# A change to a kernel

A Trainium2 kernel in Tile for eight cores. Each change is traced through the code before it is run; then its result is given, and at the end why.

## The inputs

From the reference program:

~~~python
kernel_name = 'mk_conv_seq_d1_conv_nhwc192_r4_ff4c45'
~~~

The reference program's inputs, by name, type and shape, before any split over the cores:

~~~text
x: bfloat16 [16, 56, 56, 48]
L0_conv_norm1_g: bfloat16 [48]
L0_conv_norm1_b: bfloat16 [48]
L0_conv_qkv_w: bfloat16 [48, 144]
L0_conv_qkv_b: bfloat16 [144]
L0_conv_rpb_table: bfloat16 [169, 6]
L0_conv_proj_w: bfloat16 [48, 48]
L0_conv_proj_b: bfloat16 [48]
L0_conv_norm2_g: bfloat16 [48]
L0_conv_norm2_b: bfloat16 [48]
L0_conv_fc1_w: bfloat16 [48, 192]
L0_conv_fc1_b: bfloat16 [192]
L0_conv_fc2_w: bfloat16 [192, 48]
L0_conv_fc2_b: bfloat16 [48]
~~~

## The kernel

This version passes the check below.

~~~python
from contextlib import ExitStack
import ml_dtypes
import numpy as np
import concourse.bass as bass
import concourse.tile as tile
from concourse import mybir
from concourse.kernels.custom_comms.operand import get_peer_info
from concourse.libnrt import PhysicalAddress, logical_to_physical_core_id
BF = mybir.dt.bfloat16
F32 = mybir.dt.float32
OP = mybir.AluOpType
AF = mybir.ActivationFunctionType
AX = mybir.AxisListType
ET = mybir.EngineType
SCALE = 8 ** -0.5
EPS = 1e-5
NCH = 4
NK = 3
GUARD = 2.0 ** 60
def input_shard_spec():
    return {"x": (("core_a", "core_b", "hbm"), None, None, None)}
def _constants():
    c = {}
    c["ident"] = np.eye(128)
    bm = np.zeros((128, 96))
    bm[0:48, 0:48] = 1
    bm[48:96, 48:96] = 1
    c["bm"] = bm
    mk = np.zeros((128, 3, 49))
    for kp in range(49):
        k = 48 - kp
        kj, ki = divmod(k, 7)
        for q in range(49):
            qj, qi = divmod(q, 7)
            r = (ki >= 4) != (qi >= 4)
            cc = (kj >= 4) != (qj >= 4)
            mk[kp, 0, q] = -100.0 if r else 0
            mk[kp, 1, q] = -100.0 if cc else 0
            mk[kp, 2, q] = -100.0 if (r or cc) else 0
    c["mask"] = mk.reshape(128, 147)
    ones = np.zeros((128, 6, 32))
    for h in range(6):
        ones[0:49, h, h] = 1
        ones[64:113, h, 6 + h] = 1
    ones[0:49, 0, 12:] = 1
    c["ones"] = ones.reshape(128, 192)
    rep = np.zeros((128, 128))
    for col in range(96):
        rep[96 + col // 48 * 6 + col % 48 // 8, col] = 1
    c["rep"] = rep
    off, cols, parts = {}, 0, []
    for n, a in c.items():
        off[n] = (cols, a.shape[1])
        cols += a.shape[1]
        parts.append(a)
    k6 = np.zeros((49, 128))
    for k in range(49):
        k6[48 - k, k] = 1
        k6[48 - k, 64 + k] = 1
    bf = ml_dtypes.bfloat16
    return np.concatenate(parts, 1).astype(bf), off, np.tile(k6, (1, 48)).astype(bf)
def _pieces(ch):
    upper = {0: [], 1: [(0, 11)], 2: [(11, 10)], 3: [(21, 7)]}[ch]
    out = []
    for h, segs in ((0, [(7 * ch, 7)]), (1, upper)):
        for t0, n in segs:
            cc = (h * 28 + t0 + 17) % 56
            out.append((h * 56, 53, 3, t0, cc, n))
            out.append((h * 56 + 53, 3, 0, t0, cc, n))
    return out
def kernel(tc, ins, outs):
    nc = tc.nc
    out = outs[0]
    x_d = ins["x"]
    g = {k[len("L0_conv_"):]: v for k, v in ins.items() if k != "x"}
    cst_np, off, k6_np = _constants()
    cst_d = nc.inline_tensor(cst_np, name="cst")
    k6_d = nc.inline_tensor(k6_np, name="k6c")
    V, S, P, T = nc.vector, nc.scalar, nc.gpsimd, nc.tensor
    def dap(t, offset, ap):
        full = t[tuple(slice(None) for _ in t.shape)]
        return bass.AP(tensor=full.tensor, offset=offset, ap=ap)
    def after(inst, prev, why):
        tc.add_manual_dep(inst.ins, prev.ins.name, mybir.DependencyInfo(mybir.DependencyClass.NoSync, mybir.DependencyReason.DATA), reason=why)
    with ExitStack() as es:
        cp = es.enter_context(tc.sbuf_pool(name="cp", bufs=1))
        wk = es.enter_context(tc.sbuf_pool(name="wk", bufs=2))
        ps_s = es.enter_context(tc.psum_pool(name="ps_s", bufs=2))
        ps_a = es.enter_context(tc.psum_pool(name="ps_a", bufs=1))
        ps_g = es.enter_context(tc.psum_pool(name="ps_g", bufs=3))
        es.enter_context(tc.manual_schedule())
        xall = cp.tile([112, 2, 28, 48], BF, name="xall")
        def load_x(eng, t0, n, h):
            c0 = (h * 28 + t0 + 17) % 56
            for p0, np_, r0 in ((h * 56, 53, 3), (h * 56 + 53, 3, 0)):
                eng.dma_start(
                    out=xall[p0 : p0 + np_, :, t0 : t0 + n, :],
                    in_=x_d[:, r0 : r0 + np_, c0 : c0 + n, :].rearrange("b r t c -> r b t c"),
                )
        U32 = mybir.dt.uint32
        S.preload_act_table_set("natural_log_exp_and_others")
        load_x(nc.sync, 0, 7, 0)
        load_x(nc.scalar, 0, 7, 1)
        cst = cp.tile([128, cst_np.shape[1]], BF, name="cst_s")
        C = {n: cst[:, o : o + w] for n, (o, w) in off.items()}
        vrow = cp.tile([1, 768], BF, name="vrow")
        vo = {}
        vpos = 0
        def vload(eng, name, n, src):
            nonlocal vpos
            vo[name] = vrow[0:1, vpos : vpos + n]
            eng.dma_start(out=vo[name], in_=src)
            vpos += n
        rpw = cp.tile([7, 13, 42], BF, name="rpw")
        qkvw = cp.tile([96, 144], BF, name="qkvw")
        rpb = cp.tile([49, 7, 42], BF, name="rpb")
        w0 = rpw[:, 0:7, :].rearrange("p s c -> p (s c)")
        K6 = [cp.tile([128, 6144], BF, name=f"k6_{i}") for i in range(NK)]
        projw = cp.tile([96, 48], BF, name="projw")
        fc1w = cp.tile([96, 192], BF, name="fc1w")
        fc2w = cp.tile([128, 2, 48], BF, name="fc2w")
        def k6_init(i):
            nc.sync.dma_start(out=K6[i][0:49, :], in_=k6_d[:, :])
        vload(nc.scalar, "n1g", 96, dap(g["norm1_g"], 0, [[0, 2], [1, 48]]))
        nc.sync.dma_start(out=qkvw[:], in_=dap(g["qkv_w"], 0, [[0, 2], [144, 48], [1, 144]]))
        nc.sync.dma_start(out=cst[:], in_=cst_d[:, :])
        nc.sync.dma_start(out=rpw[:], in_=dap(g["rpb_table"], 0, [[6, 7], [78, 13], [1, 42]]))
        vload(nc.sync, "n1b", 96, dap(g["norm1_b"], 0, [[0, 2], [1, 48]]))
        vload(nc.sync, "qkvb", 144, g["qkv_b"][:].unsqueeze(0))
        vo["qb"], vo["vb"] = vo["qkvb"][:, 0:48], vo["qkvb"][:, 96:144]
        nc.sync.dma_start(out=rpb[:], in_=bass.AP(tensor=w0.tensor, offset=w0.offset, ap=[list(w0.ap[0]), [42, 7], [1, 294]]))
        P.memset(K6[0][:].bitcast(U32), 0)
        k6_init(0)
        load_x(nc.sync, 7, 7, 0)
        load_x(nc.sync, 7, 4, 1)
        load_x(nc.sync, 11, 17, 1)
        X1A = cp.tile([112, NCH, 7, 2, 48], BF, name="x1")
        b2bc = cp.tile([112, 48], BF, name="b2bc")
        X1 = [X1A[:, ch] for ch in range(NCH)]
        load_x(nc.sync, 14, 14, 0)
        def late_loads():
            vload(nc.sync, "n2g", 96, dap(g["norm2_g"], 0, [[0, 2], [1, 48]]))
            vload(nc.sync, "n2b", 48, g["norm2_b"][:].unsqueeze(0))
            vload(nc.sync, "pb", 48, g["proj_b"][:].unsqueeze(0))
            vload(nc.sync, "f1", 192, g["fc1_b"][:].unsqueeze(0))
            nc.sync.dma_start(out=projw[:], in_=dap(g["proj_w"], 0, [[0, 2], [48, 48], [1, 48]]))
            nc.sync.dma_start(out=fc1w[:], in_=dap(g["fc1_w"], 0, [[0, 2], [192, 48], [1, 192]]))
        def later_loads():
            nc.sync.dma_start(out=fc2w[:, 0, :], in_=g["fc2_w"][0:128, :])
            nc.sync.dma_start(out=fc2w[:, 1, :], in_=dap(g["fc2_w"], 128 * 48, [[0, 2], [48, 64], [1, 48]]))
            nc.sync.dma_start(out=b2bc[:], in_=dap(g["fc2_b"], 0, [[0, 112], [1, 48]]))
        one = cp.tile([1, 1], BF, name="one")
        V.memset(one[:], 1.0)
        mhalf = cp.tile([112, 14], F32, name="mhalf")
        V.memset(mhalf[:], -0.5)
        scal = cp.tile([96, 2], F32, name="scal")
        guard = cp.tile([128, 16], F32, name="guard")
        gthr = cp.tile([128, 16], F32, name="gthr")
        V.memset(gthr[:, 0:15], GUARD)
        V.memset(gthr[:, 15:16], 0.5)
        gmin = cp.tile([128, 2], BF, name="gmin")
        V.memset(gmin[0:96, 0:1], 0.0)
        V.memset(gmin[:, 1:2], 1.0)
        bad = cp.tile([1, 1], mybir.dt.int32, name="bad")
        U32 = mybir.dt.uint32
        Q6, Q6f, VB, Z2 = [], [], [], []
        for i in range(2):
            Z2.append(cp.tile([96, 8, 2, 64], BF, name=f"z2_{i}"))
        for i in range(3):
            VB.append(cp.tile([128, 8, 6, 128], BF, name=f"vb_{i}"))
        for i in range(3):
            Q6f.append(cp.tile([128, 2352], BF, name=f"q6_{i}"))
            Q6.append(Q6f[i][:].rearrange("p (h w k) -> p h w k", h=6, w=8))
        V.memset(VB[0][:].bitcast(U32), 0)
        S.memzero(Q6f[0][64:128, :].bitcast(F32))
        S.memzero(Q6f[1][64:128, :].bitcast(F32))
        P.memset(Z2[0][:].bitcast(U32), 0)
        P.memset(Z2[1][:].bitcast(U32), 0)
        P.memset(K6[1][:].bitcast(U32), 0)
        P.memset(K6[2][:].bitcast(U32), 0)
        RST = []
        for i in range(2):
            rst = cp.tile([128, 392], BF, name=f"rst{i}")
            P.memset(rst[0:96, :].bitcast(U32), 0)
            RST.append(rst)
        P.memset(VB[1][:].bitcast(U32), 0)
        hTs = [cp.tile([128, 784], BF, name=f"hT{ch}") for ch in range(NCH)]
        OT = [cp.tile([128, 784], BF, name=f"ot_{ch}") for ch in range(NCH)]
        def pool_late(i):
            if i == 0:
                P.memset(Q6f[2][64:128, :].bitcast(U32), 0)
            elif i == 1:
                P.memset(VB[2][:].bitcast(U32), 0)
            else:
                for ot in OT:
                    P.memset(ot[96:128, :], 1.0)
                for hT in hTs:
                    P.memset(hT[96:128, :].bitcast(U32), 0)
        bm3 = C["bm"][0:96, :].rearrange("p (a c) -> p a c", a=2)
        def stats(src, shape, sq_eng, act_rstd, s1=None, s1_out=None):
            sh = list(shape)
            n = int(np.prod(sh[1:]))
            names = "abcd"[: len(sh) - 1]
            flat = lambda ap: ap.rearrange(f"p {' '.join(names)} -> p ({' '.join(names)})") if len(sh) > 2 else ap
            r2 = wk.tile(sh + [2], BF, name="r2", tag=f"r2{n}", bufs=3)
            sq = wk.tile(sh + [48], F32, name="sq", tag=f"sq{n}", bufs=1)
            if sq_eng == "act":
                S.activation(out=sq[:], in_=src, func=AF.Square)
            else:
                (V if sq_eng == "dve" else P).tensor_tensor(out=sq[:], in0=src, in1=src, op=OP.mult)
            if s1 is None:
                s1 = s1_out
                V.tensor_reduce(out=s1, in_=src, axis=AX.X, op=OP.add)
            yield r2
            s2 = wk.tile(sh, F32, name="s2", tag=f"s2{n}")
            V.tensor_reduce(out=s2[:], in_=sq[:], axis=AX.X, op=OP.add)
            mm = wk.tile(sh, F32, name="mm", tag=f"mm{n}")
            V.tensor_tensor(out=mm[:], in0=s1, in1=s1, op=OP.mult)
            V.scalar_tensor_tensor(out=mm[:], in0=s2[:], scalar=48.0, in1=mm[:], op0=OP.mult, op1=OP.subtract)
            V.tensor_scalar(out=mm[:], in0=mm[:], scalar1=0.0, scalar2=EPS * 2304, op0=OP.max, op1=OP.add)
            rs = wk.tile(sh, F32, name="rs", tag=f"rs{n}")
            r2v = r2[:].rearrange(f"p {' '.join(names)} e -> p ({' '.join(names)}) e")
            if act_rstd:
                yield r2
                S.activation(out=flat(rs[:]), in_=flat(mm[:]), func=AF.Ln, scale=1.0 / 2304)
                S.activation(out=r2v, in_=flat(rs[:]).unsqueeze(2).to_broadcast([sh[0], n, 2]), func=AF.Exp, scale=-0.5)
            else:
                P.tensor_tensor(out=flat(rs[:]), in0=flat(mm[:]), in1=mhalf[:, 0:n], op=OP.pow)
                yield r2
                V.tensor_scalar(out=r2v, in0=flat(rs[:]).unsqueeze(2).to_broadcast([sh[0], n, 2]), scalar1=48.0, scalar2=None, op0=OP.mult)
            yield r2
        S1X = [cp.tile([112, 2, 7], F32, name=f"s1x{ch}") for ch in range(NCH)]
        def stats1(ch, eng):
            return stats(xall[:, :, 7 * ch : 7 * ch + 7, :], [112, 2, 7], eng, True, s1_out=S1X[ch][:])
        def xslice(c0, n):
            return xall[:, :, 7 * c0 : 7 * (c0 + n), :]
        zs, zTs = {}, {}
        def prep_z(ch):
            r2, o = r2s[ch]
            z = zs[ch] = wk.tile([112, 7, 2, 48], BF, name="z")
            for b in range(2):
                V.tensor_tensor(
                    out=z[:, :, b, :].rearrange("p t (c d) -> p t c d", d=2),
                    in0=xall[:, b, 7 * ch : 7 * ch + 7, :].rearrange("p t (c d) -> p t c d", d=2),
                    in1=r2[:, b, o : o + 7].unsqueeze(2).to_broadcast([112, 7, 24, 2]),
                    op=OP.mult,
                )
        r2s = {}
        st0 = stats1(0, "act")
        colf = cp.tile([96, 4], F32, name="colf")
        colb = cp.tile([96, 4], BF, name="colb")
        pc = ps_g.tile([128, 512], F32, name="pc", tag="g")
        T.matmul(pc[0:96, 0:1], vo["n1g"], one[:], start=True, stop=True)
        V.tensor_copy(out=colf[:, 0:1], in_=pc[0:96, 0:1])
        r2s[0] = (next(st0), 0)
        next(st0)
        V.tensor_copy(out=scal[:], in_=C["bm"][0:96, 0:96].rearrange("p (a c) -> p a c", a=2)[:, :, 0])
        wraw = cp.tile([96, 2, 2, 48], BF, name="wraw")
        for a in range(2):
            V.tensor_tensor(
                out=wraw[:, :, a, :].rearrange("p m (d h) -> p m d h", h=6),
                in0=qkvw[:, 0:96].rearrange("p (m h d) -> p m d h", m=2, h=6),
                in1=bm3[:, a, :].rearrange("p (d h) -> p d h", h=6).unsqueeze(1).to_broadcast([96, 2, 8, 6]),
                op=OP.mult,
            )
        wg = cp.tile([96, 240], BF, name="wg")
        V.tensor_scalar(out=wg[:, 0:192], in0=wraw[:].rearrange("p m a c -> p (m a c)"), scalar1=colf[:, 0:1], scalar2=None, op0=OP.mult)
        V.tensor_scalar(out=wg[:, 192:240], in0=qkvw[:, 96:144], scalar1=colf[:, 0:1], scalar2=None, op0=OP.mult)
        next(st0)
        prep_z(0)
        qbr = cp.tile([1, 2, 8, 6], BF, name="qbr")
        V.tensor_copy(out=qbr[:], in_=vo["qb"].rearrange("p (h d) -> p d h", h=6).unsqueeze(1).to_broadcast([1, 2, 8, 6]))
        pw = ps_g.tile([128, 512], F32, name="pw", tag="g")
        T.matmul(pw[0:96, 0:240], C["bm"][0:96, :], wg[:], start=True, stop=True)
        T.matmul(pc[0:96, 1:2], vo["n1b"], one[:], start=True, stop=True)
        V.tensor_copy(out=colb[:, 1:2], in_=pc[0:96, 1:2])
        T.matmul(pw[0:96, 256:257], wraw[:, 0].rearrange("p a c -> p (a c)"), colb[:, 1:2], start=True, stop=False)
        T.matmul(pw[0:96, 256:257], qbr[:].rearrange("p a d h -> p (a d h)"), one[:], start=False, stop=True)
        wc = cp.tile([96, 240], BF, name="wc")
        bqs = cp.tile([96, 1], F32, name="bqs")
        wq, wk_, wv = wc[:, 0:96], wc[:, 96:192], wc[:, 192:240]
        def early2():
            V.scalar_tensor_tensor(out=wc[:], in0=pw[0:96, 0:240], scalar=-1.0 / 48, in1=wg[:], op0=OP.mult, op1=OP.add)
            V.tensor_scalar(out=bqs[:], in0=pw[0:96, 256:257], scalar1=SCALE, scalar2=None, op0=OP.mult)
        bias = cp.tile([49, 4, 6, 49], BF, name="bias")
        def bias_init(v):
            if v == 0:
                V.tensor_copy(out=bias[:, 0].rearrange("p h (j i) -> p h j i", j=7), in_=rpb[:].rearrange("p i (j h) -> p h j i", h=6))
            else:
                mk = C["mask"][0:49, (v - 1) * 49 : v * 49]
                V.tensor_tensor(out=bias[:, v], in0=bias[:, 0], in1=mk.unsqueeze(1).to_broadcast([49, 6, 49]), op=OP.add)
        def q6_init(i, v0, cpy):
            cpy(out=Q6[i][0:49, :, 0:7, :], in_=bias[:, v0].unsqueeze(2).to_broadcast([49, 6, 7, 49]))
            cpy(out=Q6[i][0:49, :, 7, :], in_=bias[:, v0 + 1])
        def vb_init(i):
            V.tensor_copy(out=VB[i][:, :, :, 96:128], in_=C["ones"].rearrange("p (h c) -> p h c", h=6).unsqueeze(1).to_broadcast([128, 8, 6, 32]))
        W = {}
        via = {"dma": nc.sync, "copy": P}
        def setup_late():
            pc = ps_g.tile([128, 512], F32, name="pc2", tag="g")
            T.matmul(pc[0:96, 0:1], vo["n2g"], one[:], start=True, stop=True)
            T.matmul(pc[0:48, 1:2], vo["n2b"], one[:], start=True, stop=True)
            T.matmul(pc[0:48, 2:3], qkvw[0:48, 96:144], colb[0:48, 1:2], start=True, stop=False)
            T.matmul(pc[0:48, 2:3], vo["vb"], one[:], start=False, stop=True)
            V.tensor_copy(out=colf[:, 2:3], in_=pc[0:96, 0:1])
            V.tensor_copy(out=colb[0:48, 2:4], in_=pc[0:48, 1:3])
            yield
            wp2 = W["p"] = cp.tile([128, 98], BF, name="wp2")
            V.memset(wp2[:], 0.0)
            V.tensor_tensor(out=wp2[0:96, 0:96].rearrange("p (a c) -> p a c", a=2), in0=projw[:].unsqueeze(1).to_broadcast([96, 2, 48]), in1=bm3, op=OP.mult)
            wg1 = cp.tile([96, 192], BF, name="wg1")
            V.tensor_scalar(out=wg1[:], in0=fc1w[:], scalar1=colf[:, 2:3], scalar2=None, op0=OP.mult)
            hi = cp.tile([48, 2, 64], BF, name="hi")
            f1b = cp.tile([1, 2, 64], BF, name="f1b")
            V.tensor_copy(out=f1b[:], in_=vo["f1"][:, 128:192].unsqueeze(1).to_broadcast([1, 2, 64]))
            V.tensor_copy(out=hi[:], in_=fc1w[0:48, 128:192].unsqueeze(1).to_broadcast([48, 2, 64]))
            yield
            p3 = ps_g.tile([128, 512], F32, name="p3", tag="g")
            T.matmul(p3[96:97, 256:304], colb[0:48, 3:4], projw[0:48, :], start=True, stop=False)
            T.matmul(p3[96:97, 256:304], one[:], vo["pb"], start=False, stop=True)
            T.matmul(p3[0:96, 0:192], C["bm"][0:96, :], wg1[:], start=True, stop=True)
            T.matmul(p3[:, 200:201], fc1w[0:48, 0:128], colb[0:48, 2:3], start=True, stop=False)
            T.matmul(p3[:, 200:201], vo["f1"][:, 0:128], one[:], start=False, stop=True)
            T.matmul(p3[:, 201:202], hi[:].rearrange("p a c -> p (a c)"), colb[0:48, 2:3], start=True, stop=False)
            T.matmul(p3[:, 201:202], f1b[:].rearrange("p a c -> p (a c)"), one[:], start=False, stop=True)
            V.tensor_copy(out=wp2[96:97, 0:96].rearrange("p (a c) -> p a c", a=2), in_=p3[96:97, 256:304].unsqueeze(1).to_broadcast([1, 2, 48]))
            wc1 = cp.tile([96, 192], BF, name="wc1")
            V.scalar_tensor_tensor(out=wc1[:], in0=p3[0:96, 0:192], scalar=-1.0 / 48, in1=wg1[:], op0=OP.mult, op1=OP.add)
            b1 = W["b1"] = cp.tile([128, 2], F32, name="b1")
            V.tensor_copy(out=b1[:], in_=p3[:, 200:202])
            yield
            wps = cp.tile([128, 2], F32, name="wps")
            V.tensor_reduce(out=wps[:], in_=wp2[:, 0:96].rearrange("p (a c) -> p a c", a=2), axis=AX.X, op=OP.add)
            V.tensor_copy(out=wp2[:, 96:98], in_=wps[:])
            w1 = W["1"] = cp.tile([128, 3, 128], BF, name="w1")
            P.memset(w1[96:128], 0.0)
            for a in range(2):
                V.tensor_scalar(out=w1[0:96, a, :], in0=wc1[:, 0:128], scalar1=scal[:, a : a + 1], scalar2=None, op0=OP.mult)
                V.tensor_scalar(out=w1[0:96, 2, a * 64 : a * 64 + 64], in0=wc1[:, 128:192], scalar1=scal[:, a : a + 1], scalar2=None, op0=OP.mult)
            w2 = W["2"] = cp.tile([128, 3, 96], BF, name="w2")
            P.memset(w2[:], 0.0)
            for a in range(2):
                P.tensor_copy(out=w2[:, a, a * 48 : a * 48 + 48], in_=fc2w[:, 0, :])
                P.tensor_copy(out=w2[a * 64 : a * 64 + 64, 2, a * 48 : a * 48 + 48], in_=fc2w[a * 64 : a * 64 + 64, 1, :])
            yield
        def transposes(z):
            pt = ps_g.tile([96, 7, 112], BF, name="pt", tag="g")
            for t in range(7):
                T.transpose(pt[:, t, :], z[:, t].rearrange("p b c -> p (b c)"), C["ident"][0:112, 0:112])
            return pt
        def prep_t(ch):
            pt = transposes(zs.pop(ch))
            zT = zTs[ch] = wk.tile([96, 784], BF, name="zT")
            V.tensor_copy(out=zT[:].rearrange("p (w t i) -> p t w i", w=16, t=7), in_=pt[:].rearrange("p t (w i) -> p t w i", w=16))
        def bufs(u):
            return K6[u % NK][:].rearrange("p (h w c) -> p h w c", h=6, w=8), Q6[u % 3], VB[u % 3], Z2[u % 2]
        def zt_of(u):
            return zTs[u // 2][:, u % 2 * 392 : u % 2 * 392 + 392]
        def half_k(u):
            k6 = bufs(u)[0]
            pk = ps_g.tile([96, 392], F32, name="pk", tag="g")
            T.matmul(pk[:], wk_, zt_of(u), start=True, stop=True)
            kk = wk.tile([96, 8, 49], BF, name="kk")
            V.tensor_copy(out=kk[:].rearrange("p w k -> p (w k)"), in_=pk[:])
            for a in range(2):
                via["dma"].dma_start(out=k6[49 + 8 * a : 57 + 8 * a, :, :, 64 * a : 64 * a + 49], in_=kk[48 * a : 48 * a + 48, :, :])
        def half_q(u, dma=None):
            q6 = bufs(u)[1]
            pq = ps_g.tile([96, 392], F32, name="pq", tag="g")
            T.matmul(pq[:], wq, zt_of(u), start=True, stop=True)
            qq = wk.tile([96, 392], BF, name="qq")
            S.activation(out=qq[:], in_=pq[:], func=AF.Identity, bias=bqs[:, 0:1], scale=SCALE)
            (dma or via["dma"]).dma_start(out=q6[49:65, :, :, :], in_=qq[:])
        def half_z(u, dma, act=False):
            z2 = bufs(u)[3]
            zt = zt_of(u).rearrange("p (w k) -> p w k", w=8)
            for a in range(2):
                if dma:
                    via["dma"].dma_start(out=z2[48 * a : 48 * a + 48, :, a, 0:49], in_=zt[48 * a : 48 * a + 48])
                elif act:
                    S.activation(out=z2[:, :, a, 0:49], in_=zt, func=AF.Identity, scale=scal[:, a : a + 1])
                else:
                    V.tensor_scalar(out=z2[:, :, a, 0:49], in0=zt, scalar1=scal[:, a : a + 1], scalar2=None, op0=OP.mult)
        def half_v(u):
            vb, z2 = bufs(u)[2:]
            pv = ps_g.tile([128, 8, 48], F32, name="pv", tag="g")
            for w in range(8):
                T.matmul(pv[:, w, :], z2[:, w].rearrange("p a k -> p (a k)"), wv, start=True, stop=True)
            vc = wk.tile([128, 8, 6, 8], BF, name="vc")
            S.copy(out=vc[:].rearrange("p w h d -> p (w h d)"), in_=pv[:].rearrange("p w c -> p (w c)"))
            for a in range(2):
                lo = a * 64
                o = vb[lo : lo + 49].rearrange("p w h c -> p w (h c)")[:, :, a * 48 : a * 48 + 1]
                dst = bass.AP(tensor=o.tensor, offset=o.offset, ap=[list(o.ap[0]), [768, 8], [136, 6], [1, 8]])
                via["copy"].tensor_copy(out=dst, in_=vc[lo : lo + 49])
        ps, avs, osbs = {}, {}, {}
        def scores(G):
            u, gp = divmod(G, 4)
            k6, q6 = bufs(u)[:2]
            s = ps_s.tile([128, 2, 512], F32, name="s")
            for j in range(2):
                w = gp * 2 + j
                for h in range(6):
                    T.matmul(s[:, j, h * 49 : h * 49 + 49], k6[:, h, w, :], q6[:, h, w, :], start=True, stop=True)
            p = ps[G] = wk.tile([128, 2, 294], BF, name="p", tag="big", bufs=7)
            S.activation(out=p[:], in_=s[:, :, 0:294], func=AF.Exp)
        def weigh(G):
            if G < 0:
                return
            u, gp = divmod(G, 4)
            vb = bufs(u)[2]
            if gp == 0:
                avs[u] = ps_a.tile([128, 392], F32, name="av")
            p = ps.pop(G)
            for j in range(2):
                w = gp * 2 + j
                for h in range(6):
                    T.matmul(avs[u][:, w * 49 : w * 49 + 49], vb[:, w, h, :], p[:, j, h * 49 : h * 49 + 49], start=(h == 0), stop=(h == 5))
        def post1(u):
            if u < 0:
                return
            av = avs.pop(u)
            osb = osbs[u] = wk.tile([128, 392], F32, name="osb")
            V.tensor_scalar(out=osb[:], in0=av[:], scalar1=1.0, scalar2=0.0, op0=OP.mult, op1=OP.add, accum_out=guard[:, u : u + 1])
        def post_r(u):
            if u < 0:
                return
            ln = wk.tile([128, 392], F32, name="ln", bufs=1)
            S.activation(out=ln[96:128, :], in_=osbs[u][96:128, :], func=AF.Ln)
            acc = {"accum_out": guard[96:128, 8 + u : 9 + u]} if u < 7 else {}
            S.activation(out=RST[u % 2][96:128, :], in_=ln[96:128, :], func=AF.Exp, scale=-1.0, **acc)
        def post2(u):
            if u < 0:
                return
            ch, n = divmod(u, 2)
            pr = ps_g.tile([128, 392], F32, name="pr", tag="g")
            T.matmul(pr[:], C["rep"], RST[u % 2][:], start=True, stop=True)
            sh = "p (w t i) -> p w t i"
            V.tensor_tensor(
                out=OT[ch][0:96].rearrange("p (t w i) -> p w t i", t=7, w=16)[:, n * 8 : n * 8 + 8],
                in0=osbs.pop(u)[0:96].rearrange(sh, w=8, t=7),
                in1=pr[0:96].rearrange(sh, w=8, t=7),
                op=OP.mult,
            )
        def mlp_a(ch, act_rstd=True, sq_eng="pool", copy=None):
            wp2 = W["p"]
            x1, ot = X1[ch], OT[ch]
            s1 = wk.tile([112, 14], F32, name="s1", tag="s1p")
            def add_s1(s1, t0, nt, sums):
                V.tensor_tensor(
                    out=s1[:, 2 * t0 : 2 * (t0 + nt)].rearrange("p (t b) -> p t b", b=2),
                    in0=sums,
                    in1=S1X[ch][:, :, t0 : t0 + nt].rearrange("p b t -> p t b"),
                    op=OP.add,
                )
            for t0, nt in ((0, 4), (4, 3)):
                p = ps_g.tile([112, nt, 98], F32, name="pp", tag="g")
                for t in range(nt):
                    T.matmul(p[:, t, :], ot[:, (t0 + t) * 112 : (t0 + t) * 112 + 112], wp2[:], start=True, stop=False)
                    T.matmul(p[:, t, 0:96], C["ident"][0:112, 0:112], xall[:, :, 7 * ch + t0 + t, :], start=False, stop=True)
                (copy or S.copy)(out=x1[0:112, t0 : t0 + nt].rearrange("p t b c -> p t (b c)"), in_=p[:, :, 0:96])
                add_s1(s1, t0, nt, p[:, :, 96:98])
            src = x1[0:112].rearrange("p t b c -> p (t b) c")
            st = stats(src, [112, 14], sq_eng, act_rstd, s1=s1[:])
            r2 = next(st)
            yield
            next(st)
            yield
            next(st)
            z = wk.tile([112, 7, 2, 48], BF, name="z")
            V.tensor_tensor(
                out=z[:].rearrange("p t b (c d) -> p (t b) c d", d=2),
                in0=src.rearrange("p g (c d) -> p g c d", d=2),
                in1=r2[:].unsqueeze(2).to_broadcast([112, 14, 24, 2]),
                op=OP.mult,
            )
            yield
            via["copy"].tensor_tensor(out=src, in0=src, in1=b2bc[:].unsqueeze(1).to_broadcast([112, 14, 48]), op=OP.add)
            pt = transposes(z)
            hT = hTs[ch]
            V.tensor_copy(out=hT[0:96, :], in_=pt[:].rearrange("p t c -> p (t c)"))
            yield
        gls = {}
        def mlp_b1(ch, parts=(0, 1, 2), single=False):
            w1, b1, w2 = W["1"], W["b1"], W["2"]
            for a in parts:
                if (ch, a) not in gls:
                    gls[ch, a] = wk.tile([128, 784], BF, name="gl", tag="big", bufs=7)
                gl = gls[ch, a]
                if single:
                    for n, pool in enumerate((ps_a, ps_g)):
                        pf = pool.tile([128, 392], F32, name="av" if n == 0 else "pf", tag="av" if n == 0 else "g")
                        T.matmul(pf[:], w1[:, a, :], hTs[ch][:, n * 392 : n * 392 + 392], start=True, stop=True)
                        S.activation(out=gl[:, n * 392 : n * 392 + 392], in_=pf[:], func=AF.Gelu, bias=b1[:, a // 2 : a // 2 + 1])
                    continue
                pf = ps_s.tile([128, 2, 512], F32, name="s")
                for n in range(2):
                    T.matmul(pf[:, n, 0:392], w1[:, a, :], hTs[ch][:, n * 392 : n * 392 + 392], start=True, stop=True)
                S.activation(out=gl[:].rearrange("p (n c) -> p n c", n=2), in_=pf[:, :, 0:392], func=AF.Gelu, bias=b1[:, a // 2 : a // 2 + 1])
        def mlp_b2(ch, y):
            w1, b1, w2 = W["1"], W["b1"], W["2"]
            x1 = X1[ch]
            gl = [gls.pop((ch, a)) for a in range(3)]
            for t0, nt in ((0, 4), (4, 3)):
                p = ps_g.tile([112, nt, 2, 48], F32, name="py", tag="g")
                for t in range(nt):
                    c = (t0 + t) * 112
                    pf = p[:, t].rearrange("p b c -> p (b c)")
                    for a in range(3):
                        T.matmul(pf, gl[a][:, c : c + 112], w2[:, a, :], start=(a == 0), stop=(a == 2))
                V.tensor_tensor(out=y[:, :, t0 : t0 + nt, :].rearrange("p b t c -> p t b c"), in0=p[:], in1=x1[:, t0 : t0 + nt], op=OP.add)
        ok = cp.tile([128, 16], BF, name="ok")
        def warm(n):
            p = ps_g.tile([128, 512], F32, name="warm", tag="g")
            for _ in range(n):
                T.matmul(p[:], C["ident"], cst[:, 0:512], start=True, stop=True)
        flag_mine = cp.tile([16, 2], BF, name="flag_mine")
        flag_all = cp.tile([16, 8, 2], BF, name="flag_all")
        def guard_flag(osb):
            low = wk.tile([128, 392], BF, name="low", bufs=1)
            V.tensor_scalar(out=low[96:128, :], in0=osb[96:128, :], scalar1=1.0 / GUARD, scalar2=0.0, op0=OP.is_lt, op1=OP.add, accum_out=guard[96:128, 15:16])
            V.tensor_tensor(out=ok[96:128, :], in0=guard[96:128, :], in1=gthr[96:128, :], op=OP.is_le)
            V.tensor_reduce(out=gmin[96:128, 0:1], in_=ok[96:128, :], axis=AX.X, op=OP.min)
        def flag_out():
            pb = ps_g.tile([128, 512], F32, name="pb", tag="g")
            T.matmul(pb[0:16, 0:1], gmin[:, 0:1].to_broadcast([128, 16]), gmin[:, 1:2], start=True, stop=True)
            V.tensor_scalar(out=flag_mine[:], in0=pb[0:16, 0:1].to_broadcast([16, 2]), scalar1=31.5, scalar2=None, op0=OP.is_lt)
            inc = cc.remote_dma_broadcast_einops(flag_all[:], flag_mine[:], remote_sem=cc.sems[2 * NCH], repeat="R p f -> S p R f")
            cc.wait_inc(cc.sems[2 * NCH], inc, acquire=[flag_all[:]])
        def flag_in():
            V.tensor_reduce(out=bad[:], in_=flag_all[0:1, :, 0], axis=AX.X, op=OP.max)
        def safe_attention(u):
            ch, n = divmod(u, 2)
            k6, q6, vb = bufs(u)[:3]
            av = ps_a.tile([128, 392], F32, name="av")
            for w in range(8):
                s = ps_s.tile([128, 2, 512], F32, name="s")
                sv = s[0:49].rearrange("p b (h c) -> p (b h) c", h=4)
                for h in range(6):
                    T.matmul(sv[:, h, :], q6[:, h, w, :], k6[:, h, w, :], start=True, stop=True)
                sc = sv[:, 0:6, :].rearrange("p h (a k) -> p h a k", a=2)[:, :, :, 0:49]
                mx = wk.tile([49, 6, 2], F32, name="mx")
                V.tensor_reduce(out=mx[:], in_=sc, axis=AX.X, op=OP.max)
                V.tensor_scalar(out=mx[:], in0=mx[:], scalar1=-1.0, scalar2=None, op0=OP.mult)
                e = wk.tile([128, 6, 2, 64], BF, name="e", tag="big", bufs=7)
                V.memset(e[:], 0.0)
                sm = wk.tile([49, 6, 2], F32, name="sm")
                for h in range(6):
                    for a in range(2):
                        S.activation(out=e[0:49, h, a, 0:49], in_=sc[:, h, a, :], func=AF.Exp, bias=mx[:, h, a : a + 1], accum_out=sm[:, h, a : a + 1])
                V.reciprocal(out=sm[:], in_=sm[:])
                for h in range(6):
                    for a in range(2):
                        V.tensor_scalar(out=e[0:49, h, a, 0:49], in0=e[0:49, h, a, 0:49], scalar1=sm[:, h, a : a + 1], scalar2=None, op0=OP.mult)
                pt = ps_g.tile([128, 6, 64], BF, name="pe", tag="g")
                for h in range(6):
                    T.transpose(pt[:, h, 0:49], e[0:49, h].rearrange("p a k -> p (a k)"), C["ident"][0:49, 0:49])
                eT = wk.tile([128, 6, 64], BF, name="eT", tag="big", bufs=7)
                V.tensor_copy(out=eT[:, :, 0:49], in_=pt[:, :, 0:49])
                for h in range(6):
                    T.matmul(av[:, w * 49 : w * 49 + 49], vb[:, w, h, :], eT[:, h, 0:49], start=(h == 0), stop=(h == 5))
            sh = "p (w t i) -> p w t i"
            V.tensor_copy(
                out=OT[ch][0:96].rearrange("p (t w i) -> p w t i", t=7, w=16)[:, n * 8 : n * 8 + 8],
                in_=av[0:96].rearrange(sh, w=8, t=7),
            )
        def safe_path():
            via["dma"], via["copy"] = nc.scalar, V
            for ch in range(NCH):
                st = stats1(ch, "act")
                r2s[ch] = (next(st), 0)
                next(st)
                next(st)
                prep_z(ch)
                prep_t(ch)
                for u in (2 * ch, 2 * ch + 1):
                    if u in (3, 6):
                        q6_init(0, 2 if u == 3 else 0, V.tensor_copy)
                    half_k(u)
                    half_q(u)
                    half_z(u, True)
                    half_v(u)
                    safe_attention(u)
                for _ in mlp_a(ch, True, "act"):
                    pass
                mlp_b1(ch)
                mlp_b2(ch, Y[ch])
                send(ch, Y[ch], True)
        ybuf = cp.tile([112, 8, 2, 28, 48], BF, name="ybuf")
        ybuf2 = nc.dram_tensor("ybuf2", [112, 8, 2, 28, 48], BF)
        cc = es.enter_context(tc.collective(replica_groups=[list(range(8))], shared_outs=[ybuf[:, 1:8], ybuf2[:, 1:8], flag_all[:]], sems=2 * NCH + 1))
        def send(ch, y, again=False):
            recv = cc.sems[ch + NCH if again else ch]
            land = ybuf2 if again else ybuf
            cols = slice(7 * ch, 7 * ch + 7)
            for arm in tc.SwitchCoreId([ET.Pool, ET.SP], n=256):
                rank = arm.logical % 8
                base = arm.logical - rank
                dst = PhysicalAddress.from_phys(logical_to_physical_core_id(base, arm.node_id_4), node_id=arm.node_id_4)
                peer = get_peer_info(arm.pa, dst)
                if rank:
                    for b in range(2):
                        cc.remote_dma(land[:, rank, b, cols, :], y[:, b], remote_sem=recv, pid=dst.pnc, routing_id=dst.rid, dma_engine_mask=peer.peer_dma_mask)
                else:
                    if again:
                        nc.sync.dma_start(out=land[:, 0, :, cols, :], in_=y)
                    elif ch == 0:
                        cc.wait_entry_barrier(synchronizes=[ybuf[:, 1:8], ybuf2[:, 1:8]])
                    tot = 0
                    for r in range(1, 8):
                        pa = PhysicalAddress.from_phys(logical_to_physical_core_id(base + r, arm.node_id_4), node_id=arm.node_id_4)
                        tot += bin(get_peer_info(pa, dst).peer_dma_mask).count("1")
                    tot *= 2
                    cc.wait_inc(recv, tot, acquire=[land[:, 1:8, :, cols, :]])
                    yv = land[:, :, :, :, :].rearrange("p r b t c -> p (r b) t c")
                    for p0, np_, r0, t0, c0, n in _pieces(ch):
                        nc.sync.dma_start(
                            out=out[:, r0 : r0 + np_, c0 : c0 + n, :].rearrange("b r t c -> r b t c"),
                            in_=yv[p0 : p0 + np_, :, t0 : t0 + n, :],
                        )
        Y = [ybuf[:, 0, :, 7 * ch : 7 * ch + 7, :] for ch in range(NCH)]
        early2()
        bias_init(0)
        bias_init(1)
        prep_t(0)
        q6_init(0, 0, V.tensor_copy)
        half_k(0)
        half_q(0)
        half_z(0, False, True)
        half_z(1, True)
        half_k(1)
        k6_init(1)
        half_v(0)
        half_q(1)
        k6_init(2)
        late_loads()
        vb_init(0)
        pool_late(0)
        st1 = stats1(1, "act")
        r2s[1] = (next(st1), 0)
        q6_init(1, 0, V.tensor_copy)
        next(st1)
        late = None
        ma = None
        stx = None
        for u in range(8):
            G = 4 * u
            nxt = u + 2 < 8
            scores(G)
            weigh(G - 2)
            if u == 0:
                next(st1)
                prep_z(1)
                vb_init(1)
            if u in (1, 3):
                next(stx)
            if nxt and u:
                half_z(u + 2, True)
                half_k(u + 2)
            if u == 2:
                stx = stats1(u // 2 + 2, "pool")
                r2s[u // 2 + 2] = (next(stx), 0)
            old = None
            if u % 2 == 1 and u >= 3:
                old = ma
                ma = mlp_a((u - 3) // 2, False, "pool")
                next(ma)
            scores(G + 1)
            weigh(G - 1)
            post1(u - 1)
            if u in (1, 3):
                prep_z((u + 3) // 2)
            if u == 0:
                half_v(1)
                prep_t(1)
                pool_late(1)
            if u == 1:
                late = setup_late()
                next(late)
            if old and u == 7:
                next(old)
            if u == 2:
                q6_init(0, 2, V.tensor_copy)
            scores(G + 2)
            post_r(u - 1)
            weigh(G)
            if nxt:
                half_q(u + 2)
            if u == 0:
                half_z(2, True)
                half_k(2)
                q6_init(2, 0, V.tensor_copy)
                stx = stats1(2, "pool")
                r2s[2] = (next(stx), 0)
            if u == 1:
                half_v(2)
                later_loads()
                next(late)
            if u == 1:
                bias_init(2)
                bias_init(3)
            if u in (1, 3):
                prep_t((u + 3) // 2)
            if old and u < 7:
                next(old)
            scores(G + 3)
            weigh(G + 1)
            if u == 7:
                next(ma)
            else:
                post2(u - 1)
            if nxt and u:
                half_v(u + 2)
            if u == 0:
                pool_late(2)
                vb_init(2)
            if u == 1:
                next(late)
            if ma and u < 7:
                next(ma)
            if u == 2:
                next(late)
            if u in (0, 2):
                next(stx)
            if u == 4:
                q6_init(0, 0, V.tensor_copy)
        weigh(30)
        weigh(31)
        post1(7)
        post_r(7)
        osb7 = osbs[7]
        mlp_b1(0, (0, 1))
        mlp_b1(0, (2,), True)
        post2(6)
        next(ma)
        post2(7)
        m3 = mlp_a(3, False, "dve", copy=V.tensor_copy)
        next(ma)
        next(m3)
        mlp_b1(1, (0, 1))
        next(m3)
        mlp_b2(0, Y[0])
        send(0, Y[0])
        mlp_b1(1, (2,))
        mlp_b1(2, (0,))
        guard_flag(osb7)
        mlp_b2(1, Y[1])
        send(1, Y[1])
        mlp_b1(2, (1, 2))
        next(m3)
        next(m3)
        mlp_b1(3, (0, 1))
        mlp_b2(2, Y[2])
        send(2, Y[2])
        flag_out()
        mlp_b1(3, (2,))
        mlp_b2(3, Y[3])
        send(3, Y[3])
        flag_in()
        flag = nc.values_load(bad[0:1, 0:1], engines=[ET.PE, ET.Activation, ET.DVE, ET.Pool, ET.SP], min_val=0, max_val=1)
        with tc.If(flag > 0):
            safe_path()
~~~

## The check

Each version is built for the chip and then run in the instruction-level simulator with its race detector on. The run must end, and the outputs must be finite and agree with the reference within bounds. A version can fail by a data race, a semaphore race, a deadlock, NaN or inf, wrong values, a read of memory that it has not written, or a refusal by the build. The simulator fills memory that was never written with NaN and refuses most reads of bytes that still belong to an earlier tile. Tile gives a tile its slot at its first write; tiles of one tag take their slots in the order in which the code first writes them, while other ready work may be reordered; a deadlock over slots is found when the kernel is built.

## Change 1, to the kernel above

~~~diff
--- before.py
+++ after.py
@@ -154,9 +154,9 @@
         mhalf = cp.tile([112, 14], F32, name="mhalf")
         V.memset(mhalf[:], -0.5)
         scal = cp.tile([96, 2], F32, name="scal")
-        guard = cp.tile([128, 16], F32, name="guard")
-        gthr = cp.tile([128, 16], F32, name="gthr")
-        V.memset(gthr[:, 0:15], GUARD)
+        guard = cp.tile([128, 17], F32, name="guard")
+        gthr = cp.tile([128, 17], F32, name="gthr")
+        V.memset(gthr[:], GUARD)
         V.memset(gthr[:, 15:16], 0.5)
         gmin = cp.tile([128, 2], BF, name="gmin")
         V.memset(gmin[0:96, 0:1], 0.0)
@@ -410,18 +410,28 @@
             u, gp = divmod(G, 4)
             vb = bufs(u)[2]
             if gp == 0:
-                avs[u] = ps_a.tile([128, 392], F32, name="av")
+                av = ps_a.tile([128, 392], F32, name="av")
+                avs[u] = (av, ps_g.tile([128, 392], F32, name="av7", tag="g")) if u == 7 else (av, av)
+            av = avs[u][gp // 2]
             p = ps.pop(G)
             for j in range(2):
                 w = gp * 2 + j
                 for h in range(6):
-                    T.matmul(avs[u][:, w * 49 : w * 49 + 49], vb[:, w, h, :], p[:, j, h * 49 : h * 49 + 49], start=(h == 0), stop=(h == 5))
+                    T.matmul(av[:, w * 49 : w * 49 + 49], vb[:, w, h, :], p[:, j, h * 49 : h * 49 + 49], start=(h == 0), stop=(h == 5))
         def post1(u):
             if u < 0:
                 return
-            av = avs.pop(u)
+            av = avs.pop(u)[0]
             osb = osbs[u] = wk.tile([128, 392], F32, name="osb")
             V.tensor_scalar(out=osb[:], in0=av[:], scalar1=1.0, scalar2=0.0, op0=OP.mult, op1=OP.add, accum_out=guard[:, u : u + 1])
+        def post_last(half):
+            if half == 0:
+                osbs[7] = wk.tile([128, 392], F32, name="osb")
+            cols = slice(196 * half, 196 * half + 196)
+            col = 16 if half else 7
+            V.tensor_scalar(out=osbs[7][:, cols], in0=avs[7][half][:, cols], scalar1=1.0, scalar2=0.0, op0=OP.mult, op1=OP.add, accum_out=guard[:, col : col + 1])
+            with nc.allow_low_precision(reason="only the output is rounded"):
+                V.reciprocal(out=RST[1][96:128, cols], in_=osbs[7][96:128, cols])
         def post_r(u):
             if u < 0:
                 return
@@ -509,7 +519,7 @@
                     for a in range(3):
                         T.matmul(pf, gl[a][:, c : c + 112], w2[:, a, :], start=(a == 0), stop=(a == 2))
                 V.tensor_tensor(out=y[:, :, t0 : t0 + nt, :].rearrange("p b t c -> p t b c"), in0=p[:], in1=x1[:, t0 : t0 + nt], op=OP.add)
-        ok = cp.tile([128, 16], BF, name="ok")
+        ok = cp.tile([128, 17], BF, name="ok")
         def warm(n):
             p = ps_g.tile([128, 512], F32, name="warm", tag="g")
             for _ in range(n):
@@ -724,23 +734,22 @@
                 next(stx)
             if u == 4:
                 q6_init(0, 0, V.tensor_copy)
+        post_last(0)
         weigh(30)
         weigh(31)
-        post1(7)
-        post_r(7)
+        post2(6)
+        post_last(1)
         osb7 = osbs[7]
         mlp_b1(0, (0, 1))
         mlp_b1(0, (2,), True)
-        post2(6)
-        next(ma)
         post2(7)
-        m3 = mlp_a(3, False, "dve", copy=V.tensor_copy)
+        m3 = mlp_a(3, False, "act")
         next(ma)
         next(m3)
         mlp_b1(1, (0, 1))
-        next(m3)
         mlp_b2(0, Y[0])
         send(0, Y[0])
+        next(m3)
         mlp_b1(1, (2,))
         mlp_b1(2, (0,))
         guard_flag(osb7)
~~~

### Trace

1. The diff in order.
 - `guard` and `gthr` grow from 16 to 17 columns. `V.memset(gthr[:], GUARD)` covers all of them, and column 15 is then set to 0.5.
 - `weigh`: for unit 7, `avs[7]` becomes a pair, an `av` tile from `ps_a` and `av7` from `ps_g` tag `g`. `gp // 2` picks between them.
 - `post1` takes `[0]` of the pair.
 - New `post_last(half)`: copies 196 columns to `osbs[7]`, sums them into guard column 7 or 16, and writes a VectorE reciprocal into `RST[1][96:128]`.
 - `ok` becomes 17 wide.
 - Tail: `post_last(0)`, `post_last(1)` replace `post1(7)`, `post_r(7)`. `post2(6)` moves up, one `next(ma)` is deleted, chunk 3's squares go to ScalarE with the default copy, and one `next(m3)` moves after `send(0, Y[0])`.

2. Guard width. Which columns of rows 96:128 are written before `guard_flag` reads all 17? `post1` runs for u-1 = 0..6 and writes columns 0..6. `post_r` writes 8..14 through `8 + u` with `u < 7`. `post_last` writes 7 and 16, and `guard_flag` itself writes 15. All 17 are covered. `gthr[:, 16]` holds GUARD, `ok` is 17 wide, and `gmin` reduces over it.

3. Accumulators of unit 7. `weigh(28)` comes at u=7 as `weigh(G)` and `weigh(29)` as `weigh(G + 1)`. Both have `gp // 2 == 0`, so they write columns 0:196 of the `ps_a` tile. Calls 30 and 31 have gp 2 and 3 and write columns 196:392 of `av7`. `post_last(0)` reads 0:196 of the first tile and `post_last(1)` reads 196:392 of the second. No unwritten column is touched. The two tiles are in different banks, so the read of half 0 does not share a bank with the matmuls of half 1. For u < 7 both members are the same tile, and `post1` pops `[0]`, which is right.

4. Could `av7` block the three `g` slots? It is first written in `weigh(30)`, not at its `tile()` call. Earlier `g` users in u=7, such as the transposes from `next(old)`, need nothing from `av7`. The next `g` tile is `pr` of `post2(6)`, then the `pf` of `mlp_b1(0, (2,), True)`. `av7` is freed by `post_last(1)`, which waits on `weigh(30)` and `weigh(31)`. The `av`-tagged tile in `ps_a` is freed by `post_last(0)`. No cycle appears.

5. Operands of `post_last`. The copy has one PSUM input and an SBUF output. The reciprocal reads SBUF rows 96:128 and writes SBUF rows 96:128 in BF. `RST[1]` rows 0:96 were zeroed by `P.memset`, and `post2(7)` reads `RST[7 % 2]`, thus `RST[1]`. Its previous reader is `post2(5)` at u=6, which tracked dependencies order. The `osb` tag has two slots: unit 5's copy went with `osbs.pop` in `post2(5)`, leaving units 6 and 7. `post2(6)` needs `RST[0]` from `post_r(6)`, issued at u=7. Legal and ordered.

6. The deleted `next(ma)`. How many advances does `mlp_a` need? It has four yields.
 - The first follows the projection, `s1` and the squares.
 - The second follows the `pow` step.
 - The third follows `z`.
 - The fourth follows the residual line with `b2bc`, `pt = transposes(z)` and `V.tensor_copy(out=hT[0:96, :], ...)`.
 So the write of `hT[0:96]` happens only in the fourth `next`.

7. Count for chunk 0: created at u=3 with one `next(ma)`, a second at the end of u=3 by `if ma and u < 7`, a third at the end of u=4, and the fourth at u=5 by `if old and u < 7`. For chunk 1: u=5 twice, the end of u=6, then u=7 by `if old and u == 7`. Both reach four.

8. Chunk 2: at u=7, `ma = mlp_a((u - 3) // 2, ...)` gives `mlp_a(2)` and one `next(ma)`. After `weigh(G + 1)`, `if u == 7: next(ma)` is the second. The closing `if ma and u < 7` does not fire. The old tail then had two: one after `post2(6)` and one after the creation of `m3`. The new tail has only the latter. That third advance computes `z` and yields. The hunk header agrees: 23 old lines against 22 new, with no other `next(ma)` added.

9. Does anything else write `hTs[2][0:96]`? `pool_late(2)` memsets only `hT[96:128, :]`. `safe_path` builds a fresh `mlp_a`, but only after the tail and under `tc.If(flag > 0)`. Nothing else stores there. Each `hTs` entry is its own `cp` tile with its own bytes.

10. Reader: `mlp_b1(2, (0,))` issues `T.matmul(pf[:, n, 0:392], w1[:, a, :], hTs[ch][:, n * 392 : n * 392 + 392], ...)`, whose moving operand is all 128 partitions. Rows 0:96 hold bytes never written in this run. Zero rows of `w1`, such as 96:128, mask nothing here. `mlp_b1(2, (1, 2))` does the same. `X1[2]` also lacks its fc2 bias add, which would be a value fault behind this one.

11. The rest: `m3` keeps four advances: one after `next(ma)`, the one moved behind `send(0, Y[0])`, and two after `mlp_b1(2, (1, 2))`. So `hTs[3]` is written before `mlp_b1(3, (0, 1))`. The `sq14` buffer for `m3` is written by ScalarE, and its previous reader on VectorE is tracked. `nc.allow_low_precision` is defined outside the printed lines.

12. Weighing: the new PSUM split and the reciprocal hold up. The lost fourth step of `mlp_a(2)` is certain on every schedule, since it is a count in Python. The first thing met is the matmul of chunk 2 reading unwritten rows of `hTs[2]`. NaN downstream would only follow from that read, so the forecast is a read of never-written memory.

Verdict before the run: it reads memory that it has not written, or goes out of bounds (chance of passing: 3 in 100).

### Result

The version read memory that it had not written, or went out of bounds.

~~~text
concourse.bass_interp.WorkerFailure: Worker process crashed during simulation: 1 (exit code 1), 2 (exit code 1), 3 (exit code 1), 4 (exit code 1), 5 (exit code 1), 6 (exit code 1), 7 (exit code 1), 8 (exit code 1)
Worker 1 raised RuntimeError: Attempt to read data for sbuf tensor hT2_182 (id: 39) accessed memory that's partially uninitialized
(The other workers' errors are in this exception's `raised`, and on stderr.)
~~~

## Trying a fix

Steps 6, 8 and 10 found this fault: `hT2_182` is `hTs[2]`, whose rows 0:96 `mlp_b1(2, (0,))` reads after only three advances of `mlp_a(2)`. A repair must supply the fourth; restoring the deleted `next(ma)` before `post2(7)` also precedes every reader.

~~~diff
--- before.py
+++ after.py
@@ -743,4 +743,5 @@
         mlp_b1(0, (0, 1))
         mlp_b1(0, (2,), True)
+        next(ma)
         post2(7)
         m3 = mlp_a(3, False, "act")
~~~

The third advance now writes `z` before `post2(7)`, and the existing one before the first `next(m3)` writes `hTs[2]` and adds `b2bc` into `X1[2]`. Both generators then take four steps. The risk is a fault hidden until now: the `g` slot of `av7`, the split guard sums in 17 columns, or the BF reciprocal. All recount cleanly: `post_last(1)` frees `av7`, and rows 96:128 are fully written, so passing is likely. Chance of passing: 88 in 100.

The patched version passed the check.

The run confirms the cause: with the fourth advance back, the uninitialized read is gone and nothing behind it fails. The patched version was not run on a chip. The patch cures the fault, since the missing instructions are issued again. It gives up only the deletion of that `next(ma)`; the `av7` split, the reciprocal and the moved calls stay. The run passed them together, so none is proven alone. The added call could also stand elsewhere, as long as the fourth advance comes before `mlp_b1(2, (0,))`.

## Why change 1 failed

The rule is that of a Python generator: code behind a `yield` runs only on the next advance, so instructions standing there are never emitted if that advance is missing. The refusal of the unwritten bytes comes from the check. Before the change, the tail's two `next(ma)` calls completed chunk 2's four stages ahead of `mlp_b1(2, (0,))`.

A chip would be harmed too (not run): by the code, chunk 2's MLP would multiply whatever bytes lay there, and its residual would lack the fc2 bias.

The trace in hindsight. The forecast was right. Steps 6 to 8 decided it, and the recounts of chunks 0, 1 and 3 in steps 7 and 11 hold. Step 9's claim that nothing else stores the missing rows also holds: only the fourth stage of `mlp_a(2)` writes them before the tail reads them. The missing bias add named in step 10 returns with the same added `next(ma)`. The patched version's pass agrees, in the simulator, with what steps 3 to 5 conclude on `av7`, the reciprocal and the slots, and it shows that the build accepts `nc.allow_low_precision`, which step 11 left open.

To carry over. When a change moves or deletes `next()` calls on a generator that emits instructions, count the advances of each generator against its yields, and check that the stage writing a buffer is emitted before that buffer's reader.
